# A change to a kernel

A Trainium2 kernel in raw Bass. Each change is traced through the code before it is run; then its result is given, and at the end why.

## The inputs

The reference program's inputs, by name, type and shape:

~~~text
x: float32 [3125, 128]
src: int32 [53125]
dst: int32 [53125]
edge_attr_128: float32 [53125, 128]
L0_gnn_W_fs: float32 [128, 64]
L0_gnn_b_fs: float32 [64]
L0_gnn_W_gn: float32 [128, 128]
L0_gnn_b_gn: float32 [128]
L0_gnn_W_gin: float32 [64, 128]
L0_gnn_b_gin: float32 [128]
L1_gnn_u: float32 [16, 128]
L1_gnn_W1: float32 [128, 512]
L1_gnn_b1: float32 [128]
L1_gnn_W2: float32 [128, 384]
L1_gnn_b2: float32 [128]
~~~

## The kernel

This version passes the check below. Parts that the changes do not touch are left out, as marked.

~~~python
import concourse.bass as bass
from concourse import mybir
from contextlib import ExitStack
N_NODES, N_EDGES, F, FE = 3125, 53125, 128, 64
P = 128
NT = -(-N_NODES // P)
NPAD = NT * P
TG = 4
GROUPS = [range(t, min(t + TG, NT)) for t in range(0, NT, TG)]
NG = len(GROUPS)
AHEAD = 2
LAG = 3
CH = 512
TPC = CH // P
RING = 4
RING2 = 8
NCH = -(-N_EDGES // (CH * RING2)) * RING2
EPAD = NCH * CH
HALF = EPAD // 2
NCH1 = NCH // 2
EC = EPAD // P
TPG = TPC - 1
NSPLIT = 3
SHARE = 2
PIECES = [range(NT * n // SHARE, NT * (n + 1) // SHARE) for n in range(SHARE)]
HOTS = RING2 // SHARE
NHOT = NCH // SHARE - 1
HC = EC // NCH1
ORDER = [0, 1, 4, 5, 2, 3, 6]
MID_GROUPS = [GROUPS[q] for q in ORDER]
PAIR = 2
XP = 4
XTRA = NCH1 // XP - 1
XJ = TPG - 1
XPARTS = [range(NT * n // XP, NT * (n + 1) // XP) for n in range(XP)]
EPS = 1e-5
DST_PAD = NPAD
WARM_UP = (36, 24)
MID = 2048
SKIP = 1 << 17
def gnn_program(nc, x, src1, src_hot1, src2, src_hot2, dst, edge_t, w_fs, b_fs, w_gn, b_gn, w_gin, b_gin, u, w1_t, b1,
                w2_t, b2, out):
    fp32, bf16, i32, u8 = mybir.dt.float32, mybir.dt.bfloat16, mybir.dt.int32, mybir.dt.uint8
    fp16 = mybir.dt.float16
    ALU = mybir.AluOpType
    ACT = mybir.ActivationFunctionType
    with ExitStack() as ctx:
        def sb(name, shape, dt=fp32):
            return ctx.enter_context(nc.sbuf_tensor(name, shape, dt))
        def sem(name):
            return ctx.enter_context(nc.semaphore(name))
        def sems(name, n):
            return [sem(f"{name}{i}") for i in range(n)]
        p_tab = nc.dram_tensor("p_tab", (NPAD, FE), fp32).ap()
        b_tab = nc.dram_tensor("b_tab", (NPAD, F), fp32).ap()
        same_dram = nc.dram_tensor("same_dram", (1, EPAD), u8).ap()
        max_rows = nc.dram_tensor("max_rows", (HALF + 1, 2 * FE), fp32).ap()
        seed_rows = nc.dram_tensor("seed_rows", (EPAD, F), fp32).ap()
        sum_rows = nc.dram_tensor("sum_rows", (EPAD + 1, F), fp32).ap()
        ident = sb("ident", [P, P])
        next_row = sb("next_row", [P, P])
        last_row = sb("last_row", [P, P])
        iota_f = sb("iota_f", [P, P])
        iota_i = sb("iota_i", [P, P], i32)
        iota_bf = sb("iota_bf", [P, NT, PAIR], bf16)
        node_i = sb("node_i", [P, NT], i32)
        node_f = sb("node_f", [P, NT])
        node_m = sb("node_m", [P, NT])
        ident_bf = sb("ident_bf", [P, P], bf16)
        ident_h = sb("ident_h", [P, P], fp16)
        zeros_bf = sb("zeros_bf", [P, P], bf16)
        eps = sb("eps", [P, 1])
        w0 = sb("w0", [P, FE + F])
        wgin = sb("wgin", [FE + 2, F])
        w1 = sb("w1", [P, 4, F])
        w2 = sb("w2", [P, 3, F])
        u0 = sb("u0", [P, 1])
        u0_wide = sb("u0_wide", [P, P])
        bias_p = sb("bias_p", [P, FE])
        bias_12 = sb("bias_12", [P, 2, F])
        bias_a = sb("bias_a", [P, F])
        bias_y = sb("bias_y", [P, F])
        xs = sb("xs", [P, NT, F])
        ht = sb("ht", [P, NT, F])
        stats = sb("stats", [P, NT, 6])
        mv = sb("mv", [P, NT, 2])
        std = sb("std", [P, NT])
        rstd = sb("rstd", [P, NT])
        shift = sb("shift", [P, NT])
        h = sb("h", [P, 2, TG, F])
        agg2_t = sb("agg2_t", [P, 2, 2, TG, P])
        res = agg2_t[:, 1, :, :, :]
        node_wide = agg2_t[:, :, :, :, :].rearrange("p a k t e -> p (a k t e)").bitcast(fp16)[:, 0:NT * P]
        node_wide = node_wide.rearrange("p (t e) -> p t e", t=NT)
        agg2_t = agg2_t[:, 0, :, :, :]
        p_out = sb("p_out", [P, NT, FE])
        agg1 = p_out
        carry = sb("carry", [P, FE])
        agg1_t = sb("agg1_t", [FE + 2, 2, TG, P])
        place = sb("place", [P, HALF], u8)
        same1 = place[:, :]
        ab = place[:, 0:4 * NT * 2 * F].bitcast(fp32).rearrange("p (t c) -> p t c", t=NT)
        agg2 = ab
        b_parts = place[:, 0:4 * NT * 2 * F].bitcast(bf16).rearrange("p (t c) -> p t c", t=NT)
        hot_src2 = p_out[:, :, :].rearrange("p t f -> p (t f)").bitcast(bf16).rearrange("p (t e) -> p t e", t=NT)
        dst_hi = sb("dst_hi", [P, EC], bf16)
        lo_bias = sb("lo_bias", [P, EC])
        same_row = sb("same_row", [P, EC], u8)
        same2 = sb("same2", [P, EPAD], u8)
        sizes = [2 * NT * NSPLIT * FE, 2 * 2 * NT * 2 * P, 4 * NT * FE, 2 * NT * P]
        ends = [sum(sizes[:n + 1]) for n in range(len(sizes))]
        parts, hot_src, rest, hot_x = (same2[:, e - n:e].bitcast(dt)
                                       for e, n, dt in zip(ends, sizes, (bf16, bf16, fp32, bf16)))
        hot_x = hot_x.rearrange("p (t e) -> p t e", t=NT)
        parts = parts.rearrange("p (t c) -> p t c", t=NT)
        hot_src = hot_src.rearrange("p (k t h e) -> p k t h e", k=2, t=NT, h=2)
        rest = rest.rearrange("p (t f) -> p t f", t=NT)
        src_i = sb("src_i", [P, NCH1, 2], i32)
        src_m = sb("src_m", [P, 2, 2], fp16)
        row_parts = sb("row_parts", [P, 2, NSPLIT, 2, FE], bf16)
        row_parts2 = row_parts[:, 0, :, :, :].rearrange("p s h f -> p s (h f)")
        src_x = sb("src_x", [P, XTRA], i32)
        src_mx = sb("src_mx", [P, 1], fp16)
        x_low = sb("x_low", [P, FE])
        src_i2 = sb("src_i2", [P, NHOT], i32)
        src_m2 = sb("src_m2", [P, 1], fp16)
        sign_lo = sb("sign_lo", [P, RING, HC, P], bf16)
        hot_hi = sb("hot_hi", [P, RING, HC // PAIR, NT, PAIR], bf16)
        upto = sb("upto", [P, NT])
        middle = sb("middle", [P, NT])
        seg_begin = sb("seg_begin", [P, NT])
        seg_end = sb("seg_end", [P, NT])
        seg_sign = sb("seg_sign", [P, NT])
        empty = sb("empty", [P, NT])
        sum_at_f = sb("sum_at_f", [P, NT])
        last_chunk = sb("last_chunk", [P, NG], i32)
        last_chunk_f = sb("last_chunk_f", [P, NG])
        in_upper = sb("in_upper", [P, 1 + NG])
        both_halves = sb("both_halves", [P, NG])
        step1_f = sb("step1_f", [P, NG])
        copies1 = sb("copies1", [P, NG], i32)
        copies2 = sb("copies2", [P, NG], i32)
        last_i = sb("last_i", [P, NT], i32)
        last_f = sb("last_f", [P, NT])
        upper = sb("upper", [P, NT])
        max_at_f = sb("max_at_f", [P, NT])
        seed_at_f = sb("seed_at_f", [P, NT])
        last_at = sb("last_at", [P, NT], i32)
        max_at = sb("max_at", [P, NT], i32)
        seed_at = sb("seed_at", [P, NT], i32)
        mid_i = sb("mid_i", [P, 1], i32)
        mid_f = sb("mid_f", [P, 1])
        is_mid = sb("is_mid", [P, NT])
        pick = sb("pick", [P, RING2, 2 * TPC], i32)
        rows = sb("rows", [P, RING2, TPC, F])
        edges = sb("edges", [P, RING, CH])
        dst_now, dst_before, dst_hi_i, dst_lo_i = (edges[:, k, 0:EC].bitcast(i32) for k in range(RING))
        seeds = sb("seeds", [P, RING, TPC, F])
        zeros = seeds[:, 0:2, :, :].rearrange("p k r f -> p (k r f)")
        fill = sb("fill", [P, 2, CH])
        msg = sb("msg", [P, 2, CH])
        scan = sb("scan", [P, 2, CH])
        back = sb("back", [P, RING, CH])
        ps = [ctx.enter_context(nc.psum_tensor(f"ps{i}", [P, 2 * CH], fp32)) for i in range(4)]
        bank = [ps[i // 2][:, (i % 2) * CH:(i % 2 + 1) * CH] for i in range(8)]
        hist = bank[4][:, 0:NT]
        seg_ps = bank[4][:, 2 * P:2 * P + 2 * NT]
        row_psx = bank[7][:, 0:NSPLIT * FE]
        src_psx = bank[6][:, P:P + P // 2].bitcast(fp16)
        bias_ps = bank[5][:, 0:2 * F]
        src_ps2 = bank[6][:, 0:P // 2].bitcast(fp16)
        row_ps2 = bank[7][:, 0:NSPLIT * F]
        row_ps = bank[5][:, 0:2 * NSPLIT * FE]
        src_ps = bank[6][:, 0:P].bitcast(fp16).rearrange("p (h e) -> p h e", h=2)
        x_loaded = sems("x_loaded", NG)
        w0_loaded = sem("w0_loaded")
        w12_loaded = sem("w12_loaded")
        dst_loaded = sem("dst_loaded")
        mid_loaded = sem("mid_loaded")
        s_pool = sem("s_pool")
        consts = sem("consts")
        dve_consts = sem("dve_consts")
        iota_ready = sem("iota_ready")
        bias_made = sem("bias_made")
        bias_ready = sem("bias_ready")
        u0_ready = sem("u0_ready")
        p_made = sem("p_made")
        g_made = sem("g_made")
        p_pre = sem("p_pre")
        p_relued = sem("p_relued")
        x0_added = sem("x0_added")
        a_made = sem("a_made")
        b_made = sem("b_made")
        a_ready = sem("a_ready")
        b_ready = sem("b_ready")
        split_dst = sem("split_dst")
        same_made = sem("same_made")
        same_stored = sem("same_stored")
        same1_loaded = sem("same1_loaded")
        same2_loaded = sem("same2_loaded")
        stats_done = sem("stats_done")
        var_done = sem("var_done")
        std_done = sem("std_done")
        rstd_done = sem("rstd_done")
        norm_ready = sem("norm_ready")
        h_ready = sem("h_ready")
        ht_made = sem("ht_made")
        ht_ready = sem("ht_ready")
        p_stored = sem("p_stored")
        act_warm = sem("act_warm")
        node_m_ready = sem("node_m_ready")
        node_wide_ready = sem("node_wide_ready")
        idents_ready = sem("idents_ready")
        src_loaded = sem("src_loaded")
        src2_loaded = sem("src2_loaded")
        hi_made = sem("hi_made")
        rest_made = sem("rest_made")
        mid_made = sem("mid_made")
        parts_ready = sem("parts_ready")
        staged = sem("staged")
        spread = sem("spread")
        hot_src_ready = sem("hot_src_ready")
        row_made = sem("row_made")
        staged_x = sem("staged_x")
        hotx_ready = sem("hotx_ready")
        partx_done = sem("partx_done")
        x_half = sem("x_half")
# ... lines 228 to 287 left out
        def gathers1(k, n):
            if k % XP != 1:
                return 2 * TPG * n
            return (2 * TPG - 1) * n + int(k == 1)
        def gathers2(k):
            return (TPC - 1, int(k == 0)) if k % SHARE == 0 else (TPC, 0)
        @block.sync
        def _(sp):
            x_v = x.rearrange("(t p) f -> p t f", p=P)
            def load_row(to, row, done):
                sp.dma_start(to, row.unsqueeze(0).to_broadcast([P, to.shape[-1]])).then_inc(done, 16)
# ... lines 299 to 309 left out
            sp.dma_start(src_i[:, :, :].rearrange("p g h -> p (g h)"), src_hot1).then_inc(src_loaded, 16)
            sp.dma_start(src_x[:, :], src1.rearrange("(m b) p c -> b c p m", b=XP)[1, 2 * XJ + 1, :, 1:],
                         allow_slow_non_contiguous=True).then_inc(src_loaded, 16)
            seed_blocks = seed_rows.rearrange("(g p r) f -> g p (r f)", p=P, r=2 * TPC)
            def feed1(i, k):
                g = RING * i + k
                if not (isinstance(i, int) and i == 0):
                    sp.wait_ge(got1[k], 16 * gathers1(k, i))
                sp.dma_start(pick[:, k, 0:2 * TPG], src1[bass.ds(g, 1), :, :].rearrange("o p c -> (o p) c")
                             ).then_inc(pick1_loaded[k], 16)
            def zero1(i, k):
                g = RING * i + k
                sp.dma_start(seed_blocks[bass.ds(g, 1), :, :].rearrange("o p c -> (o p) c"), zeros[:, :]
                             ).then_inc(zeroed, 16)
# ... lines 324 to 373 left out
            sp.wait_ge(row_made, NCH1)
            sp.wait_ge(partx_done, XP * XTRA)
            piece = EPAD // NG // P * P
            for q, g in enumerate(MID_GROUPS):
# ... lines 378 to 383 left out
            def pick2(i, k):
                c = RING2 * i + k
                if not isinstance(i, int):
                    each, more = gathers2(k)
                    sp.wait_ge(got2[k], 16 * (each * i + more))
                elif k < RING:
                    sp.wait_ge(got1[k], 16 * gathers1(k, NCH1 // RING))
                sp.dma_start(pick[:, k, 0:TPC], src2[bass.ds(c, 1), :, :].rearrange("o p c -> (o p) c")
                             ).then_inc(pick2_loaded[k], 16)
            def feed2(i, k):
                c, k4 = RING2 * i + k, k % RING
                if not isinstance(i, int):
                    pick2(i, k)
                if not isinstance(i, int) or k >= RING:
                    sp.wait_ge(summed, c - RING + 1)
                sp.dma_start(edges[:, k4, :], edge_t[bass.ds(c, 1), :, :].rearrange("o p c -> (o p) c")
# ... lines 400 to 426 left out
        def _(pool):
# ... lines 428 to 456 left out
            def gather1(i, k):
# ... lines 458 to 462 left out
                for j in range(TPG):
                    for half in range(2):
                        if (not isinstance(i, int) or RING * i + k > XP) and (k % XP, j, half) == (1, XJ, 1):
                            continue
                        nc.gpsimd.indirect_dma_start(
# ... lines 468 to 495 left out
            def gather2(i, k):
                c = RING2 * i + k
                pool.wait_ge(pick2_loaded[k], 16 * i + 16)
                if not isinstance(i, int):
                    pool.wait_ge(summed, c - RING2 + 1)
                pool.sem_inc(turn, 1)
                each, more = gathers2(k)
                for j in range(each + more if isinstance(i, int) else each):
                    nc.gpsimd.indirect_dma_start(
                        out=rows[:, k, j, :], out_offset=None, in_=b_tab[:, :],
                        in_offset=bass.IndirectOffsetOnAxis(ap=pick[:, k, j:j + 1], axis=0),
                    ).then_inc(got2[k], 16)
# ... lines 508 to 522 left out
            def norm_std(q, phase):
                n, g = phase * NG + q, (GROUPS, MID_GROUPS)[phase][q]
                act.wait_ge(var_done, n + 1)
                nc.scalar.activation(std[:, g.start:g.stop], mv[:, g.start:g.stop, 1], ACT.Sqrt,
                                     bias=eps[:, 0:1]).then_inc(std_done, 1)
            def relu_ht(q, phase):
                n, g = phase * NG + q, (GROUPS, MID_GROUPS)[phase][q]
                act.wait_ge(ht_made, n + 1)
                nc.scalar.activation(ht[:, g.start:g.stop, :].rearrange("p t f -> p (t f)"),
                                     bank[n % 2][:, 0:len(g) * P], ACT.Relu).then_inc(ht_ready, 1)
# ... lines 533 to 549 left out
            def store1(i, k):
                g = RING * i + k
                act.wait_ge(back1, g + 1)
                if not (isinstance(i, int) and i == 0):
                    act.wait_ge(stored1[k], 16 * i)
                nc.scalar.copy(back[:, k, :], bank[2 + k % 2]).then_inc(copied1, 1)
                act.wait_ge(copied1, g + 1)
                act.dma_start(max_chunks[bass.ds(g, 1), :, :].rearrange("o p c -> (o p) c"), back[:, k, :]
                              ).then_inc(stored1[k], 16)
            def split_row(i, k):
                g = RING * i + k
                act.wait_ge(row_made, g + 1)
                if not (isinstance(i, int) and g < 2):
                    act.wait_ge(rows_t, g - 1)
                nc.scalar.copy(row_parts[:, k % 2, :, :, :],
                               row_ps.rearrange("p (h s f) -> p s h f", h=2, s=NSPLIT)).then_inc(row_split, 1)
            def hist_signs(i, k):
                n = RING * i + k
                if not (isinstance(i, int) and i == 0):
                    act.wait_ge(hist_added, n - RING + 1)
                for j in range(HC):
                    last = nc.scalar.activation(sign_lo[:, k, j, :], iota_f[:, :], ACT.Sign,
                                                bias=lo_bias[:, bass.ds(HC * n + j, 1)])
                last.then_inc(sign_ready, 1)
# ... lines 574 to 594 left out
            def copy_agg1(q):
                m = len(MID_GROUPS[q])
                act.wait_ge(agg1_turned, q + 1)
                if q >= 2:
                    act.wait_ge(gin_done, q - 1)
                nc.scalar.copy(agg1_t[0:FE, q % 2, 0:m, :].rearrange("p t f -> p (t f)"), bank[2][0:FE, 0:m * P]
                               ).then_inc(agg1_t_ready, 1)
# ... lines 602 to 614 left out
            def relu2(i, k):
                c = RING2 * i + k
                act.wait_ge(pre_ready, c + 1)
                nc.scalar.activation(bank[2 + k % 2], msg[:, k % 2, :], ACT.Relu).then_inc(relued, 1)
            def store2(i, k):
                c, k4 = RING2 * i + k, k % RING
                act.wait_ge(back2, c + 1)
                if not (isinstance(i, int) and c < RING):
                    act.wait_ge(stored2[k4], 32 * i + 16 * (k // RING))
                nc.scalar.copy(back[:, k4, :], bank[4 + k % 2]).then_inc(copied2, 1)
                act.wait_ge(copied2, c + 1)
                act.dma_start(sum_chunks[bass.ds(c, 1), :, :].rearrange("o p c -> (o p) c"), back[:, k4, :]
                              ).then_inc(stored2[k4], 16)
            def split_row2(i, k):
                n = HOTS * i + k // SHARE
                act.wait_ge(piece_done, SHARE * (n + 1))
                if not (isinstance(n, int) and n == 0):
                    act.wait_ge(summed, SHARE * n + 1)
                nc.scalar.copy(row_parts2.rearrange("p s f -> p (s f)"), row_ps2).then_inc(row2_split, 1)
            def finish2(i, k, last=False):
                if k % SHARE == SHARE - 1 and not (last and k >= RING2 - SHARE):
                    split_row2(i, k)
                relu2(i, k)
                if not (isinstance(i, int) and i == 0 and k == 0):
                    store2(i if k else i - 1, (k - 1) % RING2)
# ... lines 640 to 642 left out
                nc.scalar.copy(b_parts[:, g.start:g.stop, 0:F], ab[:, g.start:g.stop, F:]).then_inc(b_hi_made, 1)
            for q, g in enumerate(GROUPS):
                act.wait_ge(b_rest_made, q + 1)
                nc.scalar.copy(b_parts[:, g.start:g.stop, F:2 * F], h[:, q % 2, 0:len(g), :]).then_inc(b_mid_made, 1)
            for k in range(RING2):
                finish2(0, k)
            with act.Fori(1, NCH // RING2 - 1) as i:
                for k in range(RING2):
                    finish2(i, k)
            for k in range(RING2):
                finish2(NCH // RING2 - 1, k, last=True)
            store2(NCH // RING2 - 1, RING2 - 1)
            for k in range(RING):
                act.wait_ge(stored2[k], 16 * (NCH // RING))
                act.sem_inc(copied2, 1)
            for q, g in enumerate(GROUPS):
                m = len(g)
                act.wait_ge(agg2_turned, q + 1)
                if q >= 2:
                    act.wait_ge(out_prod, q - 1)
                nc.scalar.copy(agg2_t[:, q % 2, 0:m, :].rearrange("p t f -> p (t f)"), bank[7][:, 0:m * P]
                               ).then_inc(agg2_t_ready, 1)
        @block.vector
        def _(dve):
            nc.vector.memset(fill[:, 1, CH - 1:CH], 0.0)
            nc.vector.memset(scan[:, 1, CH - 1:CH], 0.0)
            nc.vector.memset(agg1_t[FE:, :, :, :], 1.0)
            nc.vector.memset(in_upper[:, :], 0.0)
            nc.vector.memset(eps[:, :], EPS).then_inc(dve_consts, 1)
            dve.wait_ge(iota_ready, 1)
            nc.vector.tensor_scalar(node_m[:, :], node_i[:, :], MID, None, ALU.subtract).then_inc(node_m_ready, 1)
            def norm_stats(q, phase):
                n, g = phase * NG + q, (GROUPS, MID_GROUPS)[phase][q]
                for t in g:
                    last = nc.vector.bn_stats(stats[:, t, :], xs[:, t, :])
                last.then_inc(stats_done, 1)
                dve.wait_ge(stats_done, n + 1)
                for t in g:
                    last = nc.vector.bn_aggr(mv[:, t, :], stats[:, t, :])
                last.then_inc(var_done, 1)
            def norm_scale(q, phase):
                n, g = phase * NG + q, (GROUPS, MID_GROUPS)[phase][q]
                g0, g1 = g.start, g.stop
                dve.wait_ge(std_done, n + 1)
                nc.vector.reciprocal(rstd[:, g0:g1], std[:, g0:g1]).then_inc(rstd_done, 1)
                dve.wait_ge(rstd_done, n + 1)
                nc.vector.scalar_tensor_tensor(out=shift[:, g0:g1], in0=mv[:, g0:g1, 0], scalar=-1.0,
                                               in1=rstd[:, g0:g1], op0=ALU.mult, op1=ALU.mult
                                               ).then_inc(norm_ready, 1)
            def make_p(q):
                g = GROUPS[q]
                m = len(g)
                dve.wait_ge(p_made, q + 1)
                nc.vector.tensor_tensor(p_out[:, g.start:g.stop, :],
                                        bank[2 + q % LAG][:, 0:m * FE].rearrange("p (t f) -> p t f", f=FE),
                                        bias_p[:, :].unsqueeze(1).to_broadcast([P, m, FE]), ALU.add).then_inc(p_pre, 1)
                dve.wait_ge(p_pre, q + 1)
                nc.vector.tensor_scalar_max(p_out[:, g.start:g.stop, :], p_out[:, g.start:g.stop, :], 0.0
                                            ).then_inc(p_relued, 1)
            for q in range(AHEAD):
                dve.wait_ge(x_loaded[q], 16)
                norm_stats(q, 0)
                if q == 0:
                    norm_scale(0, 0)
            for q in range(NG):
                if q > 0:
                    norm_scale(q, 0)
                if q == 1:
                    dve.wait_ge(dst_loaded, 32)
                    nc.vector.tensor_tensor(same_row[:, :], dst_now[:, :], dst_before[:, :], ALU.is_equal
                                            ).then_inc(same_made, 1)
                if q + AHEAD < NG:
                    dve.wait_ge(x_loaded[q + AHEAD], 16)
                    norm_stats(q + AHEAD, 0)
                if q == LAG:
                    dve.wait_ge(w0_loaded, 16 * 3)
                if q >= LAG:
                    make_p(q - LAG)
            for q in range(NG - LAG, NG):
                make_p(q)
            dve.wait_ge(consts, 1)
            nc.vector.tensor_copy(ident_bf[:, :], ident[:, :])
            nc.vector.tensor_copy(ident_h[:, :], ident[:, :]).then_inc(idents_ready, 1)
            def stage(i, k):
                g = RING * i + k
                if not (isinstance(i, int) and g < 2):
                    dve.wait_ge(spread, g - 1)
                nc.vector.tensor_scalar(src_m[:, k % 2, :], src_i[:, bass.ds(g, 1), :].rearrange("p o h -> p (o h)"),
                                        MID, None, ALU.subtract).then_inc(staged, 1)
            def hots(i, k):
                g = RING * i + k
                dve.wait_ge(spread, g + 1)
                if not (isinstance(i, int) and g < 2):
                    dve.wait_ge(row_made, g - 1)
                nc.vector.tensor_tensor(hot_src[:, k % 2, :, :, :],
                                        src_ps.unsqueeze(1).to_broadcast([P, NT, 2, P]),
                                        node_wide[:, :, :].unsqueeze(2).to_broadcast([P, NT, 2, P]), ALU.is_equal
                                        ).then_inc(hot_src_ready, 1)
            def stage_x(n):
                if not (isinstance(n, int) and n == 0):
                    dve.wait_ge(spread, XP * (n - 1) + 2 if not (isinstance(n, int) and n == 1) else 1)
                nc.vector.tensor_scalar(src_mx[:, :], src_x[:, bass.ds(n, 1)], MID, None, ALU.subtract
                                        ).then_inc(staged_x, 1)
            def hots_x(n, b):
                g = XPARTS[b]
                dve.wait_ge(spread, XP * n + 2 if not (isinstance(n, int) and n == 0) else 1)
                if not (isinstance(n, int) and n == 0):
                    dve.wait_ge(partx_done, XP * (n - 1) + b + 1)
                nc.vector.tensor_tensor(hot_x[:, g.start:g.stop, :],
                                        src_psx.unsqueeze(1).to_broadcast([P, len(g), P]),
                                        node_wide[:, g.start:g.stop, :], ALU.is_equal).then_inc(hotx_ready, 1)
            def add_x(n, k):
                dve.wait_ge(partx_done, XP * (n + 1))
                nc.vector.tensor_copy(x_low[:, :], row_psx[:, 2 * FE:]).then_inc(x_half, 1)
                dve.wait_ge(x_half, 2 * n + 1)
                nc.vector.tensor_tensor(x_low[:, :], row_psx[:, FE:2 * FE], x_low[:, :], ALU.add).then_inc(x_half, 1)
                dve.wait_ge(x_half, 2 * n + 2)
                if not (isinstance(n, int) and XP * (n + 1) + 1 < RING):
                    dve.wait_ge(rows_t, XP * (n + 1) + 2 - RING)
                nc.vector.tensor_tensor(rows[:, (k + 1) % RING, XJ, FE:], row_psx[:, 0:FE], x_low[:, :], ALU.add
                                        ).then_inc(x_summed, 1)
            dve.wait_ge(src_loaded, 32)
            stage(0, 0)
            stage(0, 1)
            stage_x(0)
            dve.wait_ge(node_wide_ready, 1)
            hots(0, 0)
            dve.wait_ge(hi_made, 1)
            nc.vector.tensor_tensor(rest[:, :, :], p_out[:, :, :], parts[:, :, 0:FE], ALU.subtract).then_inc(rest_made, 1)
            for q, g in enumerate(GROUPS):
                dve.wait_ge(g_made, q + 1)
                dve.wait_ge(h_ready, q + 1)
                nc.vector.tensor_tensor(xs[:, g.start:g.stop, :], xs[:, g.start:g.stop, :],
                                        bank[q % 2][:, 0:len(g) * F].rearrange("p (t f) -> p t f", f=F), ALU.add
                                        ).then_inc(x0_added, 1)
                if q == NG // 2:
                    dve.wait_ge(mid_made, 1)
                    nc.vector.tensor_tensor(parts[:, :, 2 * FE:], rest[:, :, :], parts[:, :, FE:2 * FE], ALU.subtract
                                            ).then_inc(parts_ready, 1)
            nc.vector.tensor_scalar(dst_hi_i[:, :], dst_now[:, :], 7, None, ALU.arith_shift_right)
            nc.vector.tensor_scalar(dst_lo_i[:, :], dst_now[:, :], P - 1, None, ALU.bitwise_and).then_inc(split_dst, 1)
            dve.wait_ge(split_dst, 1)
            nc.vector.tensor_copy(dst_hi[:, :], dst_hi_i[:, :])
            nc.vector.tensor_scalar(lo_bias[:, :], dst_lo_i[:, :], -1.0, 0.5, ALU.mult, ALU.add)
            dve.wait_ge(iota_ready, 1)
            nc.vector.tensor_copy(iota_f[:, :], iota_i[:, :])
            nc.vector.tensor_copy(iota_bf[:, :, :], iota_i[:, 0:NT].unsqueeze(2).to_broadcast([P, NT, PAIR]))
            nc.vector.tensor_copy(node_f[:, :], node_i[:, :])
            dve.wait_ge(mid_loaded, 16)
            nc.vector.tensor_copy(mid_f[:, :], mid_i[:, :]).then_inc(split_dst, 1)
            dve.wait_ge(split_dst, 2)
            nc.vector.tensor_scalar(is_mid[:, :], node_f[:, :], mid_f[:, 0:1], None, ALU.is_equal)
            dve.wait_ge(w12_loaded, 16 * 8)
            nc.vector.tensor_copy(u0_wide[:, :], u0[:, 0:1].to_broadcast([P, P])).then_inc(u0_ready, 1)
            dve.wait_ge(bias_made, 1)
            nc.vector.tensor_tensor(bias_a[:, :], bias_ps[:, 0:F], bias_12[:, 0, :], ALU.add)
            nc.vector.tensor_tensor(bias_y[:, :], bias_ps[:, F:], bias_12[:, 1, :], ALU.add).then_inc(bias_ready, 1)
            def hist_hots(i, k):
                n, sets = RING * i + k, HC // PAIR
                if not (isinstance(i, int) and i == 0):
                    dve.wait_ge(hist_added, n - RING + 1)
                nc.vector.tensor_tensor(hot_hi[:, k, :, :, :],
                                        dst_hi[:, bass.ds(HC * n, HC)].rearrange("p (s o c) -> p s o c", s=sets, o=1)
                                        .to_broadcast([P, sets, NT, PAIR]),
                                        iota_bf[:, :, :].unsqueeze(1).to_broadcast([P, sets, NT, PAIR]),
                                        ALU.is_equal).then_inc(hot_ready, 1)
            def scan1(i, k):
                g = RING * i + k
                peeled = isinstance(i, int) and i == 0
                if not peeled or k > 0:
                    dve.wait_ge(scanned1, g)
                if not peeled or k >= 2:
                    dve.wait_ge(back1, g - 1)
                dve.wait_ge(rows_t, g + 1)
                nc.vector.tensor_tensor_scan(scan[:, k % 2, :], same1[:, bass.ds(CH * g, CH)], bank[k % 2],
                                             scan[:, (k + 1) % 2, CH - 1:CH], ALU.mult, ALU.max
                                             ).then_inc(scanned1, 1)
            for k in range(RING):
                hist_hots(0, k)
            hots_x(0, 0)
            hots(0, 1)
            stage(0, 2)
            dve.wait_ge(same1_loaded, 32)
            def work1(i, k, ahead=True):
                g, per = RING * i + k, RING // XP
                looped = not isinstance(i, int)
                if ahead:
                    hist_hots(i + 1, k)
                scan1(i, k)
                if k % XP == 0 and (looped or 0 < g <= XP * XTRA):
                    add_x(per * i + k // XP - 1, k)
                if ahead or k + 2 < RING:
                    hots(i + (k + 2) // RING, (k + 2) % RING)
                if looped or g + 1 < XP * XTRA:
                    hots_x(per * i + (k + 1) // XP, (k + 1) % XP)
                if k % XP == XP // 2 and (looped or g // XP + 1 < XTRA):
                    stage_x(per * i + k // XP + 1)
                if ahead or k + 3 < RING:
                    stage(i + (k + 3) // RING, (k + 3) % RING)
            for k in range(RING):
                work1(0, k)
            with dve.Fori(1, NCH1 // RING - 2) as i:
                for k in range(RING):
                    work1(i, k)
            for k in range(RING):
                work1(NCH1 // RING - 2, k)
            step = [0]
            def link(ins):
                step[0] += 1
                ins.then_inc(seg_step, 1)
                dve.wait_ge(seg_step, step[0])
            def take_counts():
                dve.wait_ge(hist_done, 1)
                link(nc.vector.tensor_copy(seg_sign[:, :], hist))
            def place_segments():
                whole = NG - 1
                dve.wait_ge(seg_moved, 1)
                link(nc.vector.tensor_tensor_scan(upto[:, :], zeros_bf[:, 0:NT], seg_ps[:, NT:], 0.0, ALU.add, ALU.add))
                link(nc.vector.scalar_tensor_tensor(out=middle[:, :], in0=seg_ps[:, NT:], scalar=-0.5, in1=upto[:, :],
                                                    op0=ALU.mult, op1=ALU.add))
                nc.vector.scalar_tensor_tensor(out=seg_begin[:, :], in0=seg_ps[:, 0:NT], scalar=0.5, in1=middle[:, :],
                                               op0=ALU.mult, op1=ALU.add)
                link(nc.vector.scalar_tensor_tensor(out=seg_end[:, :], in0=seg_sign[:, :], scalar=0.5, in1=middle[:, :],
                                                    op0=ALU.mult, op1=ALU.add))
                nc.vector.tensor_tensor(empty[:, :], seg_begin[:, :], seg_end[:, :], ALU.is_equal)
                link(nc.vector.tensor_scalar(last_f[:, :], seg_end[:, :], -1.0, 0.0, ALU.add, ALU.max))
                nc.vector.tensor_copy(last_i[:, :], last_f[:, :])
                link(nc.vector.tensor_scalar(upper[:, :], last_f[:, :], float(HALF), float(1 - EPAD), ALU.is_ge, ALU.mult))
                nc.vector.tensor_scalar(last_chunk[:, 0:whole], last_i[:, TG - 1:NT - 1:TG], CH.bit_length() - 1, None,
                                        ALU.arith_shift_right)
                nc.vector.tensor_scalar(last_chunk[:, whole:], last_i[:, NT - 1:], CH.bit_length() - 1, None,
                                        ALU.arith_shift_right)
                link(nc.vector.scalar_tensor_tensor(out=max_at_f[:, :], in0=last_f[:, :], scalar=2.0, in1=upper[:, :],
                                                    op0=ALU.mult, op1=ALU.add))
                nc.vector.tensor_copy(last_chunk_f[:, :], last_chunk[:, :])
                link(nc.vector.scalar_tensor_tensor(out=max_at_f[:, :], in0=empty[:, :], scalar=float(2 * HALF),
                                                    in1=max_at_f[:, :], op0=ALU.mult, op1=ALU.max))
                nc.vector.tensor_scalar(in_upper[:, 1:], last_chunk_f[:, :], float(NCH1), None, ALU.is_ge)
                nc.vector.scalar_tensor_tensor(out=sum_at_f[:, :], in0=empty[:, :], scalar=float(EPAD),
                                               in1=last_f[:, :], op0=ALU.mult, op1=ALU.max)
                link(nc.vector.scalar_tensor_tensor(out=seed_at_f[:, :], in0=empty[:, :], scalar=float(SKIP),
                                                    in1=seg_begin[:, :], op0=ALU.mult, op1=ALU.add))
                nc.vector.tensor_tensor(both_halves[:, :], in_upper[:, 1:], in_upper[:, 0:NG], ALU.subtract)
                link(nc.vector.scalar_tensor_tensor(out=step1_f[:, :], in0=in_upper[:, 1:], scalar=float(-NCH1),
                                                    in1=last_chunk_f[:, :], op0=ALU.mult, op1=ALU.add))
                link(nc.vector.scalar_tensor_tensor(out=step1_f[:, :], in0=both_halves[:, :], scalar=float(NCH1 - 1),
                                                    in1=step1_f[:, :], op0=ALU.mult, op1=ALU.max))
                nc.vector.tensor_copy(max_at[:, :], max_at_f[:, :])
                nc.vector.tensor_copy(last_at[:, :], sum_at_f[:, :])
                nc.vector.tensor_copy(seed_at[:, :], seed_at_f[:, :])
                nc.vector.tensor_scalar(copies2[:, :], last_chunk_f[:, :], float(RING + 1), None, ALU.add)
                nc.vector.tensor_scalar(copies1[:, :], step1_f[:, :], float(RING + 1), None, ALU.add
                                        ).then_inc(rows_known, 1)
            for k in range(RING):
                work1(NCH1 // RING - 1, k, ahead=False)
                if k == 0:
                    take_counts()
                if k == 1:
                    place_segments()
            dve.wait_ge(carry_loaded, 16)
            def clean_agg1(q):
                g = MID_GROUPS[q]
                dve.wait_ge(agg_got[ORDER[q]], 16 * len(g))
                for t in g:
                    last = nc.vector.scalar_tensor_tensor(out=agg1[:, t, :], in0=carry[:, :], scalar=is_mid[:, t:t + 1],
                                                          in1=agg1[:, t, :], op0=ALU.mult, op1=ALU.max)
                last.then_inc(agg1_ready, 1)
            def add_gin(q):
                g0, g1 = MID_GROUPS[q].start, MID_GROUPS[q].stop
                dve.wait_ge(gin_done, q + 1)
                nc.vector.tensor_tensor(xs[:, g0:g1, :], xs[:, g0:g1, :],
                                        bank[3][:, 0:(g1 - g0) * F].rearrange("p (t f) -> p t f", f=F), ALU.add
                                        ).then_inc(x1_ready, 1)
                dve.wait_ge(x1_ready, q + 1)
            def norm(q):
                n = NG + q
                norm_scale(q, 1)
                dve.wait_ge(norm_ready, n + 1)
                dve.wait_ge(ht_made, n - 1)
                for j, t in enumerate(MID_GROUPS[q]):
                    last = nc.vector.tensor_scalar(h[:, n % 2, j, :], xs[:, t, :], rstd[:, t:t + 1], shift[:, t:t + 1],
                                                   ALU.mult, ALU.add)
                last.then_inc(h_ready, 1)
            dve.wait_ge(x0_added, NG)
            clean_agg1(0)
            for q in range(AHEAD):
                clean_agg1(q + 1)
                add_gin(q)
                norm_stats(q, 1)
                norm(q)
            for q in range(NG):
                g0, g1 = MID_GROUPS[q].start, MID_GROUPS[q].stop
                if q + AHEAD < NG:
                    add_gin(q + AHEAD)
                    norm_stats(q + AHEAD, 1)
                if q + AHEAD + 1 < NG:
                    clean_agg1(q + AHEAD + 1)
                dve.wait_ge(a_made, q + 1)
                nc.vector.tensor_tensor(ab[:, g0:g1, 0:F], bank[5][:, 0:(g1 - g0) * F].rearrange("p (t f) -> p t f", f=F),
                                        bias_a[:, :].unsqueeze(1).to_broadcast([P, g1 - g0, F]), ALU.add
                                        ).then_inc(a_ready, 1)
                if q + AHEAD < NG:
                    norm(q + AHEAD)
            def fill2(i, k):
                c = RING2 * i + k
                peeled = isinstance(i, int) and i == 0
                dve.wait_ge(seeds_t, c + 1)
                if not peeled or k > 0:
                    dve.wait_ge(filled2, c)
                nc.vector.tensor_tensor_scan(fill[:, k % 2, :], same2[:, bass.ds(CH * c, CH)], bank[k % 2],
                                             fill[:, (k + 1) % 2, CH - 1:CH], ALU.mult, ALU.add
                                             ).then_inc(filled2, 1)
            def join2(i, k):
                c = RING2 * i + k
                peeled = isinstance(i, int) and i == 0
                dve.wait_ge(summed, c + 1)
                dve.wait_ge(filled2, c + 1)
                if not peeled or k >= 2:
                    dve.wait_ge(scanned2, c - 1)
                nc.vector.tensor_tensor(msg[:, k % 2, :], fill[:, k % 2, :], bank[2 + k % 2], ALU.add
                                        ).then_inc(pre_ready, 1)
            def scan2(i, k):
                c = RING2 * i + k
                peeled = isinstance(i, int) and i == 0
                dve.wait_ge(relued, c + 1)
                if not peeled or k > 0:
                    dve.wait_ge(scanned2, c)
                if not peeled or k >= 2:
                    dve.wait_ge(back2, c - 1)
                nc.vector.tensor_tensor_scan(scan[:, k % 2, :], same2[:, bass.ds(CH * c, CH)], bank[2 + k % 2],
                                             scan[:, (k + 1) % 2, CH - 1:CH], ALU.mult, ALU.add
                                             ).then_inc(scanned2, 1)
            def stage2(n):
                if not (isinstance(n, int) and n == 0):
                    dve.wait_ge(spread2, n)
                nc.vector.tensor_scalar(src_m2[:, :], src_i2[:, bass.ds(n, 1)], MID, None, ALU.subtract
                                        ).then_inc(staged2, 1)
            def hots2(i, k):
                c, g = RING2 * i + k, PIECES[k % SHARE]
                dve.wait_ge(spread2, HOTS * i + k // SHARE + 1)
                if not (isinstance(i, int) and c < SHARE):
                    dve.wait_ge(piece_done, c - SHARE + 1)
                nc.vector.tensor_tensor(hot_src2[:, g.start:g.stop, :],
                                        src_ps2.unsqueeze(1).to_broadcast([P, len(g), P]),
                                        node_wide[:, g.start:g.stop, :], ALU.is_equal).then_inc(hot2_ready, 1)
            def work2(i, k, last=False):
                fill2(i, k)
                if not (isinstance(i, int) and i == 0 and k == 0):
                    scan2(i if k else i - 1, (k - 1) % RING2)
                join2(i, k)
                if not (last and k + 1 >= RING2 - SHARE):
                    hots2(i + (k + 1) // RING2, (k + 1) % RING2)
                if k % SHARE == 0 and not (last and k >= RING2 - 2 * SHARE):
                    stage2(HOTS * i + k // SHARE + 1)
            dve.wait_ge(src2_loaded, 16)
            stage2(0)
            for q in range(NG + 1):
                if q < NG:
                    g0, g1 = GROUPS[q].start, GROUPS[q].stop
                    dve.wait_ge(b_hi_made, q + 1)
                    if q >= 2:
                        dve.wait_ge(b_parts_ready, q - 1)
                    nc.vector.tensor_tensor(h[:, q % 2, 0:g1 - g0, :], ab[:, g0:g1, F:], b_parts[:, g0:g1, 0:F],
                                            ALU.subtract).then_inc(b_rest_made, 1)
                if q == 0:
                    dve.wait_ge(b_stored, 16 * NG)
                if q > 0:
                    g0, g1 = GROUPS[q - 1].start, GROUPS[q - 1].stop
                    dve.wait_ge(b_mid_made, q)
                    dve.wait_ge(b_rest_made, min(q + 1, NG))
                    nc.vector.tensor_tensor(b_parts[:, g0:g1, 2 * F:3 * F], h[:, (q - 1) % 2, 0:g1 - g0, :],
                                            b_parts[:, g0:g1, F:2 * F], ALU.subtract).then_inc(b_parts_ready, 1)
            hots2(0, 0)
            dve.wait_ge(same2_loaded, 16 * NG)
            for k in range(RING2):
                work2(0, k)
            with dve.Fori(1, NCH // RING2 - 1) as i:
                for k in range(RING2):
                    work2(i, k)
            for k in range(RING2):
                work2(NCH // RING2 - 1, k, last=True)
            scan2(NCH // RING2 - 1, RING2 - 1)
            for q in range(NG):
                g0, g1 = GROUPS[q].start, GROUPS[q].stop
                m = g1 - g0
                dve.wait_ge(out_prod, q + 1)
                nc.vector.tensor_tensor(res[:, q % 2, 0:m, :],
                                        bank[q][:, 0:m * F].rearrange("p (t f) -> p t f", f=F),
                                        bias_y[:, :].unsqueeze(1).to_broadcast([P, m, F]), ALU.add).then_inc(out_pre, 1)
                dve.wait_ge(out_pre, q + 1)
                nc.vector.scalar_tensor_tensor(out=xs[:, g0:g1, :].rearrange("p t f -> p (t f)"),
# ... lines 1034 to 1037 left out
        def _(pe):
            def turn_h(q, phase):
                n = phase * NG + q
                pe.wait_ge(h_ready, n + 1)
                if n >= 2:
                    pe.wait_ge(ht_ready, n - 1)
                for j in range(len((GROUPS, MID_GROUPS)[phase][q])):
                    last = nc.tensor.transpose(bank[n % 2][:, j * P:(j + 1) * P], h[:, n % 2, j, :], ident[:, :])
                last.then_inc(ht_made, 1)
            def times(to, g, weights, made, stop=True):
                w = weights.shape[-1]
                for j, t in enumerate(g):
                    last = nc.tensor.matmul(to[:, j * w:(j + 1) * w], ht[:, t, :], weights, start=True, stop=stop)
                last.then_inc(made, 1)
            def warm_up(n):
                for _ in range(n):
                    nc.tensor.matmul(bank[7][:, 0:P], zeros_bf[:, :], zeros_bf[:, :], start=True, stop=True)
# ... lines 1055 to 1066 left out
            def spread_src(i, k, x=None):
# ... lines 1068 to 1073 left out
                elif g > 0:
                    pe.wait_ge(hotx_ready, min(max(g - 1, 1), XP * XTRA))
                for half in range(2):
                    last = nc.tensor.transpose(src_ps[:, half, :],
# ... lines 1078 to 1082 left out
            def part_x(n, b):
                pe.wait_ge(hotx_ready, XP * n + b + 1)
                if b == 0 and not (isinstance(n, int) and n == 0):
                    pe.wait_ge(x_summed, n)
                for t in XPARTS[b]:
                    last = nc.tensor.matmul(row_psx, hot_x[:, t, :], parts[:, t, :], start=(t == 0), stop=(t == NT - 1))
                last.then_inc(partx_done, 1)
# ... lines 1090 to 1099 left out
            def make_rows(i, k):
                g = RING * i + k
                pe.wait_ge(hot_src_ready, g + 1)
                if not (isinstance(i, int) and g < 1):
                    pe.wait_ge(row_split, g)
                for half in range(2):
                    for t in range(NT):
                        last = nc.tensor.matmul(row_ps[:, half * NSPLIT * FE:(half + 1) * NSPLIT * FE],
                                                hot_src[:, k % 2, t, half, :], parts[:, t, :],
                                                start=(t == 0), stop=(t == NT - 1))
                last.then_inc(row_made, 1)
            def hist_set(i, k):
                pe.wait_ge(hot_ready, RING * i + k + 1)
                pe.wait_ge(sign_ready, RING * i + k + 1)
                for j in range(HC):
                    last = nc.tensor.matmul(hist, sign_lo[:, k, j, :], hot_hi[:, k, j // PAIR, :, j % PAIR],
                                            start=False, stop=False)
                last.then_inc(hist_added, 1)
            def seg_products():
                pe.wait_ge(seg_step, 1)
                pe.wait_ge(s_pool, 5)
                nc.tensor.matmul(seg_ps[:, 0:NT], next_row[:, :], seg_sign[:, :], start=True, stop=True)
                nc.tensor.matmul(seg_ps[:, NT:], last_row[:, :], seg_sign[:, :], start=True, stop=True
                                 ).then_inc(seg_moved, 1)
            def turn1(i, k, ahead=True):
                g, per = RING * i + k, RING // XP
                looped = not isinstance(i, int)
                peeled = isinstance(i, int) and i == 0
                pe.wait_ge(got1[k], 16 * gathers1(k, i + 1))
                if k % XP == 1 and (looped or g > XP):
                    pe.wait_ge(x_summed, per * i + k // XP)
                if not peeled or k >= 2:
                    pe.wait_ge(scanned1, g - 1)
                for j in range(TPG):
# ... lines 1134 to 1138 left out
                last.then_inc(rows_t, 1)
                if ahead or k + 2 < RING:
                    spread_src(i + (k + 2) // RING, (k + 2) % RING,
                               x=per * i + (k + 1) // XP if k % XP == XP - 1 and (looped or (g + 1) // XP < XTRA) else None)
                if ahead:
                    hist_set(i + 1, k)
                elif k == 1:
                    seg_products()
                if ahead or k + 1 < RING:
                    make_rows(i + (k + 1) // RING, (k + 1) % RING)
                if looped or g < XP * XTRA:
                    part_x(per * i + k // XP, k % XP)
                pe.wait_ge(scanned1, g + 1)
                if not peeled or k >= 2:
                    pe.wait_ge(copied1, g - 1)
                for j in range(TPC):
# ... lines 1155 to 1176 left out
            def turn_agg1(q):
                pe.wait_ge(agg1_ready, q + 1)
                if q > 0:
                    pe.wait_ge(agg1_t_ready, q)
                for j, t in enumerate(MID_GROUPS[q]):
                    last = nc.tensor.transpose(bank[2][0:FE, j * P:(j + 1) * P], agg1[:, t, :], ident[:, :])
                last.then_inc(agg1_turned, 1)
            def gin(q):
                pe.wait_ge(agg1_t_ready, q + 1)
                if q > 0:
                    pe.wait_ge(x1_ready, q)
                for j in range(len(MID_GROUPS[q])):
                    last = nc.tensor.matmul(bank[3][:, j * F:(j + 1) * F], agg1_t[:, q % 2, j, :], wgin[:, :],
                                            start=True, stop=True)
                last.then_inc(gin_done, 1)
# ... lines 1192 to 1209 left out
            def front2(i, k):
# ... lines 1211 to 1213 left out
                pe.wait_ge(seeds_loaded[k4], 32 * i + 16 * (k // RING) + 16)
                if not peeled or k >= 2:
                    pe.wait_ge(filled2, c - 1)
                for j in range(TPC):
                    last = nc.tensor.transpose(bank[k % 2][:, j::TPC], seeds[:, k4, j, :], ident[:, :])
                last.then_inc(seeds_t, 1)
                pe.wait_ge(edges_loaded[k4], 32 * i + 16 * (k // RING) + 16)
                if not peeled or k >= 2:
                    pe.wait_ge(scanned2, c - 1)
                nc.tensor.matmul(bank[2 + k % 2], w1[:, 2, :], edges[:, k4, :], start=True, stop=False)
# ... lines 1224 to 1234 left out
            def back_2(i, k):
                c = RING2 * i + k
                peeled = isinstance(i, int) and i == 0
                pe.wait_ge(scanned2, c + 1)
                if not peeled or k >= 2:
                    pe.wait_ge(copied2, c - 1)
                for j in range(TPC):
                    last = nc.tensor.transpose(bank[4 + k % 2][:, j * P:(j + 1) * P], scan[:, k % 2, j::TPC],
                                               ident[:, :])
                last.then_inc(back2, 1)
            def spread2_src(n):
                pe.wait_ge(staged2, n + 1)
                if not (isinstance(n, int) and n == 0):
                    pe.wait_ge(hot2_ready, SHARE * n)
                nc.tensor.transpose(src_ps2, src_m2[:, 0:1].to_broadcast([P, P]), ident_h[:, :]).then_inc(spread2, 1)
            def piece2(i, k):
                c = RING2 * i + k
                pe.wait_ge(hot2_ready, c + 1)
                if k % SHARE == 0 and not (isinstance(i, int) and c == 0):
                    pe.wait_ge(row2_split, HOTS * i + k // SHARE)
                for t in PIECES[k % SHARE]:
                    last = nc.tensor.matmul(row_ps2, hot_src2[:, t, :], b_parts[:, t, 0:NSPLIT * F],
                                            start=(t == 0), stop=(t == NT - 1))
                last.then_inc(piece_done, 1)
            def work2(i, k, last=False):
                front2(i, k)
                if k % SHARE == SHARE - 1 and not (last and k >= RING2 - 2 * SHARE):
                    spread2_src(HOTS * i + k // SHARE + 1)
                if not (last and k >= RING2 - SHARE):
                    piece2(i, k)
                if not (isinstance(i, int) and i == 0 and k == 0):
                    back_2(i if k else i - 1, (k - 1) % RING2)
# ... lines 1267 to 1282 left out
            def turn_agg2(q):
                pe.wait_ge(agg_got[q], 32 * len(GROUPS[q]))
                if q > 0:
                    pe.wait_ge(agg2_t_ready, q)
                for j, t in enumerate(GROUPS[q]):
                    last = nc.tensor.transpose(bank[7][:, j * P:(j + 1) * P], agg2[:, t, 0:F], ident[:, :])
                last.then_inc(agg2_turned, 1)
# ... lines 1290 to 1296 left out
def kernel(x, src, dst, edge_attr_128, L0_gnn_W_fs, L0_gnn_b_fs, L0_gnn_W_gn, L0_gnn_b_gn, L0_gnn_W_gin,
# ... lines 1298 to 1318 left out
    ins = [nc.dram_tensor(name, a.shape, mybir.dt.from_np(a.dtype), kind="ExternalInput").ap()
           for name, a in arrays.items()]
    out = nc.dram_tensor("out", (N_NODES, F), mybir.dt.float32, kind="ExternalOutput").ap()
# ... lines 1322 to 1325 left out
~~~

## The check

Each version is built for the chip and then run in the instruction-level simulator with its race detector on. The run must end, and the outputs must be finite and agree with the reference within bounds. A version can fail by a data race, a semaphore race, a deadlock, NaN or inf, wrong values, a read of memory that it has not written, or a refusal by the build. The simulator fills memory that was never written with NaN and refuses most reads of bytes that still belong to an earlier tile. The race detector takes semaphore waits and drains, with what follows from them, as order. Queue order serves between TensorE's matmuls and transposes, except in the row-tile case below; on another engine it does not order a compute instruction's write after an earlier compute instruction's read, whatever the distance. It also counts as data races, when nothing orders them, two engines on one PSUM bank and 32-partition quadrant, reads included; two matmuls from different row tiles of one tiling mode into one bank and quadrant; and two Pool instructions in which different Q7 cores both read or both write the same 16 partitions, the cores being counted from each operand's start partition. A wait on an engine's compute instruction covers its earlier compute instructions. Most reads of SBUF or PSUM bytes last written under another tensor's name are refused, padding included.

## Change 1, to the kernel above

~~~diff
--- before.py
+++ after.py
@@ -29,7 +29,7 @@
 ORDER = [0, 1, 4, 5, 2, 3, 6]
 MID_GROUPS = [GROUPS[q] for q in ORDER]
 PAIR = 2
-XP = 4
+XP = 2
 XTRA = NCH1 // XP - 1
 XJ = TPG - 1
 XPARTS = [range(NT * n // XP, NT * (n + 1) // XP) for n in range(XP)]
~~~

### Trace

1. The only hunk changes `XP = 4` to `XP = 2`. Derived values:
   - `XTRA = NCH1 // XP - 1` goes from 12 to 25 (NCH1 = 104 // 2 = 52).
   - `XPARTS` goes from four pieces to two, tiles 0-11 and 12-24.
   - `src_x` becomes [128, 25].
   - `per = RING // XP` goes from 1 to 2.
   - Touched: `gathers1`, the gather1 skip, `stage_x`, `hots_x`, `add_x`, `part_x`, the `x=` argument of `spread_src`; semaphores `staged_x`, `spread`, `hotx_ready`, `partx_done`, `x_half`, `x_summed`, `got1`; banks 6 and 7.

2. Does the `src_x` load still fit? `rearrange("(m b) p c -> b c p m", b=XP)[1, 2 * XJ + 1, :, 1:]` gives m = 26 and, from 1, 25 columns, equal to XTRA. They belong to chunks 3, 5, ..., 51.

3. Do the gather counts agree? The skip needs `RING * i + k > XP` and `(k % XP, j, half) == (1, XJ, 1)`. Chunk 1 is not above 2, so it issues 6. Chunk 3 is above 2, so it issues 5. `gathers1(1, 1)` = 5 + 1 = 6 and `gathers1(3, 1)` = 5. Later trips add 5 to slots 1 and 3, and 6 to slots 0 and 2. The counts match.

4. Does `add_x` fill the right slot in time? At g = 2 it is `add_x(0, 2)`: it waits `partx_done` ≥ 2 and writes `rows[:, 3, XJ, FE:]`, the half skipped for chunk 3. In loop trip i, k = 0 gives n = 2i − 1 and k = 2 gives n = 2i. The slot wait `rows_t` ≥ 2(n+1) + 2 − 4 is g − 2, exactly the turn of chunk g − 3, the slot's former user. At the end g = 50 gives n = 24 and fills chunk 51. PE waits `x_summed` ≥ 2i + k // 2, which at g = 3 is 1 and at g = 51 is 25. These agree.

5. Does the spread numbering agree? `turn1` at g = 1 calls `spread_src(0, 3, x=1)`, the fourth spread, and `hots_x(1, ...)` waits `spread` ≥ 2·1 + 2 = 4. At g = 3 it spreads chunk 5 with x = 2, count 6 = 2·2 + 2. The last is g = 47, chunk 49, x = 24, count 50. The numbers are consistent, but they say nothing about when `src_mx` is staged.

6. Is item 1 staged before its spread is required? DVE order within `work1` is `hist_hots`, `scan1`, `add_x`, `hots`, `hots_x`, `stage_x`, `stage`. `stage_x(0)` ran before the loop.
   - DVE g = 0: `hots(0, 2)` needs `spread` ≥ 3; `hots_x(0, 1)`; no `stage_x`, since `k % XP == XP // 2` now means k odd; `stage(0, 3)` makes `staged` 4.
   - DVE g = 1: `hots(0, 3)` waits `spread` ≥ 4, then `hots_x(1, 0)` waits `spread` ≥ 4 too. Only after both comes `stage_x(1)`, which would raise `staged_x` to 2.
   - PE g = 1: the fourth spread is the call with x = 1, which must transpose `src_mx` of item 1.
   With XP = 4, item 1 was staged at g = 2 and its spread, for chunk 5, was first awaited at g = 3. That gap has vanished.

7. What does PE wait for there? Parts of `spread_src` are left out, so the `staged_x` wait is not printed. `stage_x` increments `staged_x` and the consumer of `src_mx` is this call. If it waits for item 1 (`staged_x` ≥ 2), PE stops with `spread` at 3, and DVE stops in `hots(0, 3)` with `staged_x` at 1. `stage_x(1)` lies behind that wait on an in-order queue, so a cycle is closed. If no such wait exists, `staged` ≥ 4 is met by g = 0 and covers nothing of `stage_x(1)`; the transpose would then take item 0's stale column, with wrong values or a race. Neither branch gives a correct run.

8. Can anything release the cycle? `spread` is raised only by further spreads, all behind this one on PE. `hotx_ready` is already 2, `hot_src_ready` is 3, and `partx_done` ≥ 1 comes from `part_x(0, 0)` at g = 0. No other engine stages `src_mx`.

9. Does a fault come earlier? The second spread of bank 6 in question, chunk 2, waits `hotx_ready` ≥ 1. `hots_x(0, 1)` is issued after `hots(0, 2)`, so it follows spread 3. Spread 4 would have to wait for it, and DVE gets there freely. No earlier printed access is unordered.

10. Counts, shapes and slot reuse adapt to XP = 2, while the DVE order does not. The stall is met at g = 1 of the peeled trip on every schedule, given the expected `staged_x` wait. A race is the smaller alternative, should that hidden wait be absent. The forecast is a deadlock between DVE in `hots(0, 3)` and PE in `spread_src(0, 3, x=1)`.

Verdict before the run: it deadlocks (chance of passing: 3 in 100).

### Result

The version deadlocked.

~~~text
DeadlockException: Deadlock detected!
simulate(): machine quiescent with 7 timeline(s) still parked — deadlock:
  Core 0: PE waits for DVE, DVE waits for PE.
  The program has branches, so an instruction said to be still to come may never run.
  Core 0: PE is stuck at I-3920 (Matmult, kernel.py:1081): staged_x (Sem155) is 1 and must be >= 2. DVE I-2414 (TensorScalarPtr, kernel.py:744) would add 1, but comes 4 instructions after I-2408, where DVE is stuck; 5 more instructions would add to it.
  Core 0: DVE is stuck at I-2408 (EventSemaphore, just before kernel.py:737): spread (Sem152) is 3 and must be >= 4. PE I-3920 (Matmult, kernel.py:1081) would add 1, but PE is stuck at it; 12 more instructions would add to it.
  Core 0: SP is stuck at I-6533 (FusedRegOps, just before kernel.py:318): got1_2 (Sem177) is 96 and must be >= 192. PL I-774 (DMACopy, kernel.py:467) would add 16, but comes 2 instructions after I-771, where PL is stuck; 5 more instructions would add to it.
  Core 0: ACT is stuck at I-1400 (EventSemaphore, just before kernel.py:564): row_made (Sem154) is 2 and must be >= 3. PE I-3982 (Matmult, kernel.py:1107) would add 1, but comes 60 instructions after I-3920, where PE is stuck; 13 more instructions would add to it.
  Core 0: PL is stuck at I-771 (EventSemaphore, just before kernel.py:467): rows_t (Sem180) is 2 and must be >= 3. PE I-4010 (Matmult, kernel.py:1137) would add 1, but comes 84 instructions after I-3920, where PE is stuck; 13 more instructions would add to it.
~~~

## Trying a fix

Steps 6 and 7 found this fault: PE's `staged_x` stays at 1 against 2, and DVE's `spread` at 3 against 4. The repair must put `stage_x(n)` before `hots` of chunk 2n + 1, thus in `work1` at g = 2n - 2.

~~~diff
--- before.py
+++ after.py
@@ -836,5 +836,5 @@
                 if looped or g + 1 < XP * XTRA:
                     hots_x(per * i + (k + 1) // XP, (k + 1) % XP)
-                if k % XP == XP // 2 and (looped or g // XP + 1 < XTRA):
+                if k % XP == XP // 2 - 1 and (looped or g // XP + 1 < XTRA):
                     stage_x(per * i + k // XP + 1)
                 if ahead or k + 3 < RING:
~~~

Item n is now staged at g = 2n - 2, one chunk before its spread. Its overwrite wait, `spread` at least 2n (1 for n = 1), covers the transpose of item n - 1, and `hots` there already awaited 2n + 1. Items 1 to 24 are each staged once, the last at g = 46. The counts of `partx_done`, `hotx_ready` and `x_summed` agree. The risk is a left-out wait that still suits only XP = 4. Chance of passing: 88 in 100.

The patched version passed the check.

The run confirms that staging at even k cures the cycle; the patched version was not run on a chip. It keeps `XP = 2` and gives up nothing of the change. The try's "thus in `work1` at g = 2n - 2" is too narrow: `stage_x(n)` placed ahead of `hots` at g = 2n - 1 also precedes the wait on `spread`. The left-out waits that its forecast feared raised no error.

## Why change 1 failed

The deciding rule is from the code and the message: on an in-order queue, an increment placed behind a wait that needs it never comes. With `XP = 4` the staging came at g = 2, and the first spread carrying item 1 came at g = 3. The Trainium skill's page "Debugging Trainium Hangs" names unsatisfiable semaphore waits as a cause, so a chip would hang too (not run).

The trace in hindsight. Step 6 decided it by listing DVE's order at g = 0 and g = 1, and step 7 closed the cycle. Step 7 rested on a left-out wait of `spread_src`. The message shows that the wait exists, so the stale-column branch falls away. One false detail: step 9 says "The second spread of bank 6 in question, chunk 2"; chunk 2 is the third spread, after chunks 0 and 1. Its `hotx_ready` ≥ 1 is right. The counts in steps 2 to 5 (25 columns, 6 and 5 gathers, last spread count 50) recount correctly, and the patched version passed with them unchanged.

To carry over. When a constant that sets how often side work is interleaved changes, check on the first trips that each staging step still precedes, on its own in-order queue, the wait that depends on its consumer; matching totals do not show this.
